# A change to a kernel

A Trainium2 kernel in raw Bass. Each change is traced through the code before it is run; then its result is given, and at the end why.

## The inputs

The reference program's inputs, by name, type and shape:

~~~text
x: float32 [2, 1024, 256]
ctx_1024: float32 [2, 64, 256]
mask_BxS2_bf1: bool [2, 64]
mask_SxS2_bk1: bool [1024, 64]
mask_BxSxS2_ik1: int32 [2, 1024, 64]
g_xattn: float32 [4]
g_ffn: float32 [4]
L0_xattn_Wq: float32 [256, 256]
L0_xattn_bq: float32 [256]
L0_xattn_Wk: float32 [256, 256]
L0_xattn_bk: float32 [256]
L0_xattn_Wv: float32 [256, 256]
L0_xattn_bv: float32 [256]
L0_xattn_Wo: float32 [256, 256]
L0_xattn_bo: float32 [256]
L0_xattn_gamma: float32 [256]
L0_xattn_beta: float32 [256]
L0_ffn_Wr: float32 [256, 8]
L0_ffn_br: float32 [8]
L0_ffn_W1: float32 [8, 256, 1024]
L0_ffn_b1: float32 [8, 1024]
L0_ffn_W2: float32 [8, 1024, 256]
L0_ffn_b2: float32 [8, 256]
L1_xattn_Wq: float32 [256, 256]
L1_xattn_bq: float32 [256]
L1_xattn_Wk: float32 [256, 256]
L1_xattn_bk: float32 [256]
L1_xattn_Wv: float32 [256, 256]
L1_xattn_bv: float32 [256]
L1_xattn_Wo: float32 [256, 256]
L1_xattn_bo: float32 [256]
L1_ffn_Wg: float32 [8, 256, 1024]
L1_ffn_Wu: float32 [8, 256, 1024]
L1_ffn_Wd: float32 [8, 1024, 256]
L2_xattn_Wq: float32 [256, 256]
L2_xattn_Wk: float32 [256, 256]
L2_xattn_Wv: float32 [256, 256]
L2_xattn_wq_h: float32 [256, 16]
L2_xattn_bq_h: float32 [16]
L2_xattn_wk_h: float32 [256, 16]
L2_xattn_bk_h: float32 [16]
L2_xattn_wv_h: float32 [256, 16]
L2_xattn_bv_h: float32 [16]
L2_xattn_Wo: float32 [256, 256]
L2_ffn_router_w: float32 [8, 256]
L2_ffn_w1: float32 [8, 256, 1024]
L2_ffn_b1: float32 [8, 1024]
L2_ffn_w2: float32 [8, 1024, 256]
L2_ffn_b2: float32 [8, 256]
L3_xattn_wq_kernel: float32 [256, 256]
L3_xattn_wq_bias: float32 [256]
L3_xattn_wk_kernel: float32 [256, 256]
L3_xattn_wk_bias: float32 [256]
L3_xattn_wv_kernel: float32 [256, 256]
L3_xattn_wv_bias: float32 [256]
L3_xattn_wo_kernel: float32 [256, 256]
L3_xattn_wo_bias: float32 [256]
L3_ffn_gate_w: float32 [256, 8]
L3_ffn_gate_b: float32 [8]
L3_ffn_w1: float32 [8, 256, 1024]
L3_ffn_b1: float32 [8, 1024]
L3_ffn_w2: float32 [8, 1024, 256]
L3_ffn_b2: float32 [8, 256]
~~~

## The kernel

This version passes the check below. Parts that the changes do not touch are left out, as marked.

~~~python
from contextlib import ExitStack
import numpy as np
import concourse.bass as bass
from concourse import mybir
ALU = mybir.AluOpType
ACT = mybir.ActivationFunctionType
AX = mybir.AxisListType
F32 = mybir.dt.float32
F32R = mybir.dt.float32r
BF16 = mybir.dt.bfloat16
U8 = mybir.dt.uint8
I32 = mybir.dt.int32
U32 = mybir.dt.uint32
P = 128
B, SEQ, D = 2, 1024, 256
S2 = 64
T = B * SEQ
NT = T // P
TB = NT // B
KD = D // P
GROUP = 4
GT = GROUP * P
NG = NT // GROUP
H, HD = 16, 16
HC = P // HD
# ... lines 26 to 30 left out
E = 8
# ... lines 32 to 62 left out
def build(nc, a, out, subs):
    with ExitStack() as ctx:
        def sb(name, shape, dt=F32, stack=ctx):
            return stack.enter_context(nc.sbuf_tensor(name, shape, dt))
        def sem(name):
            return ctx.enter_context(nc.semaphore(name))
        xs = sb("xs", [P, NT, D])
        lnx = sb("lnx", [P, NT, D])
        xT = sb("xT", [P, KD, T])
# ... lines 72 to 82 left out
        ctxT = sb("ctxT", [P, KD, P])
# ... lines 84 to 86 left out
        bcol = sb("bcol", [P, 4])
        mask8 = sb("mask8", [P, TB, S2], U8)
        wat = sb("wat", [P, 4, KD, D])
# ... lines 90 to 93 left out
        ps = ctx.enter_context(nc.psum_tensor("ps", [P, 8, 512], F32))
# ... lines 95 to 125 left out
        xflat = xT[:, :, :].rearrange("p k t -> p (k t)")
# ... lines 127 to 131 left out
        with ExitStack() as attn_mem:
# ... lines 133 to 143 left out
            kblk = sb("kblk", [P, B, KD, HC, S2], stack=mha_mem)
            vblk = sb("vblk", [P, B, PAIRS, VC], stack=mha_mem)
            hones = sb("hones", [P, 2, HD], stack=mha_mem)
            kt = sb("kt", [P, KD, P], stack=mha_mem)
            qt = sb("qt", [P, 2, KD, P], stack=mha_mem)
# ... lines 149 to 201 left out
        in_ctx, in_gate = sem("in_ctx"), sem("in_gate")
        in_x = [sem(f"in_x{g}") for g in range(NG)]
        in_wat, in_bias, in_mask = sem("in_wat"), sem("in_bias"), sem("in_mask")
        const_done, gates_done = sem("const_done"), sem("gates_done")
        ctx_tr, ctxT_done = sem("ctx_tr"), sem("ctxT_done")
        bn_done, var_done, std_done, ln_done = sem("bn_done"), sem("var_done"), sem("std_done"), sem("ln_done")
        tr_done, xt_done, xl_done = sem("tr_done"), sem("xt_done"), sem("xl_done")
        x_done, link_s = sem("x_done"), sem("link_s")
        a0_kv, a0_kmin, a0_kexp, a0_k, a0_kvcopy = (
            sem(f"a0_{n}") for n in ("kv", "kmin", "kexp", "k", "kvcopy"))
        a0_q, a0_r, a0_add, a0_den, a0_bo, a0_num, a0_o, a0_proj, a0_res, a0_beta, a0_xb, a0_gam, std_ln = (
            sem(f"a0_{n}") for n in
            ("q", "r", "add", "den", "bo", "num", "o", "proj", "res", "beta", "xb", "gam", "ln"))
        w_in = [sem(f"w_in{q}") for q in range(4)]
        w_hi, w_lo = sem("w_hi"), sem("w_lo")
        f_up, f_hi, f_lo, f_used, f_back = (sem(f"f_{n}") for n in ("up", "hi", "lo", "used", "back"))
        p_raw = [sem("p_raw0"), sem("p_raw1")]
        p_wsum, p_whi, p_wup, p_wdown = (sem(f"p_{n}") for n in ("wsum", "whi", "wup", "wdown"))
# ... lines 220 to 227 stand in the diff
        in_moe = sem("in_moe")
        r_logits, r_sub, r_exp, r_mask, r_rank, r_idx = (sem(f"r_{n}") for n in ("logits", "sub", "exp", "mask", "rank", "idx"))
        nmr_done = sem("nmr_done")
        r_lt, r_lc, wr_zero = (sem(f"r_{n}") for n in ("lt", "lc", "wr"))
        r_item, r_code, r_hot, r_tok, ln_kept = sem("r_item"), sem("r_code"), sem("r_hot"), sem("r_tok"), sem("ln_kept")
        x_tr, x_hi, x_lo, y_out, y_tr, y_copied = (
            sem(n) for n in ("x_tr", "x_hi", "x_lo", "y_out", "y_tr", "y_copied"))
        m_act, y_half = sem("m_act"), sem("y_half")
        sum_set, w_ready, w_kept = sem("sum_set"), sem("w_ready"), sem("w_kept")
        w_got = [sem("w_got0"), sem("w_got1")]
        x_in = [sem("x_in0"), sem("x_in1")]
        y_st = [sem("y_st0"), sem("y_st1")]
        fetched = [sem(f"fetched{g}") for g in range(NG)]
        a2_w, a2_wc, a2_kv, a2_kvb, a2_mask, a2_pool, in_a2 = (sem(f"a2_{n}") for n in ("w", "wc", "kv", "kvb", "mask", "pool", "in"))
        a2_q, a2_qc, a2_s, a2_min, a2_max, a2_sub, a2_exp, a2_ptr, a2_pt, a2_av, a2_rs, a2_oh, a2_tr, a2_ot, a2_proj = (
            sem(f"a2_{n}") for n in ("q", "qc", "s", "min", "max", "sub", "exp", "ptr", "pt", "av", "rs", "oh", "tr", "ot", "proj"))
# ... lines 244 to 247 left out
        def x_block(kj, tp):
            k, j = int(kj[0]) - 1, int(kj[1]) - 1
            return xT[:, k, (2 * tp + j) * GT:(2 * tp + j + 1) * GT]
# ... lines 251 to 275 left out
        COUNTS = {f"ffn{l}": (4 * ITEMS[l], ITEMS[l], ITEMS[l] * FC, ITEMS[l]) for l in ITEMS}
# ... lines 277 to 287 left out
        MOE = [l for l in (0, 2, 3) if f"ffn{l}" in subs]
        FETCHED, MC, ROW_MOVES, HOT, W_MOVES = {}, {}, {}, {}, {}
        for l in MOE:
            before = [b for b in MOE if b < l]
            MC[f"ffn{l}"] = sum(ITEMS[b] * FC for b in before)
# ... lines 293 to 297 left out
        WAT = {layer: i + 1 for i, layer in enumerate(l for l in (0, 1, 2, 3) if f"attn{l}" in subs)}
        MASKS = {layer: i + 1 for i, layer in enumerate(l for l in (1, 2, 3) if f"attn{l}" in subs)}
        N = {name: i for i, name in enumerate(subs)}
        X = [NT * sum(name not in ("ffn0", "ffn2", "ffn3") for name in subs[:i]) for i in range(len(subs) + 1)]
        @block.sync
        def _(sp):
# ... lines 304 to 318 left out
            def expert_weights(layer, e, u, pieces=range(4)):
                w1, w2 = a[f"L{layer}_w1"], a[f"L{layer}_w2"]
                for q in pieces:
                    sp.wait_ge(w_lo, PIECES[f"ffn{layer}"] + 4 * u + q + 1)
# ... lines 323 to 327 left out
            def keep_tokens(layer):
                for g in range(NG):
                    sp.wait_ge(ln_done, NT * N[f"ffn{layer}"] + GROUP * (g + 1))
# ... lines 331 to 336 left out
            def moe(layer):
                items, tiles = ITEMS[layer], IR[layer] // P
                def expert_of(e):
                    return sp.value_load(item_expert[0:1, bass.ds(e, 1)], min_val=0, max_val=E - 1) if layer == 0 else e
# ... lines 341 to 351 left out
            def load_wat(n):
                if n > 0:
                    before = max(l for l in range(n) if f"attn{l}" in N)
                    sp.wait_ge(x_done, X[N[f"attn{before}"] + 1])
                for i in range(4):
                    sp.dma_start(wat[:, i, :, :], a[f"attn{n}"][i].rearrange("(k p) e -> p k e", p=P)).then_inc(in_wat, 16)
# ... lines 358 to 364 left out
            def load_vectors(layer):
# ... lines 366 to 369 left out
                for i, v in enumerate(("bq", "bk")):
                    sp.dma_start(bcol[:, KD * i:KD * (i + 1)], a[f"L{layer}_{v}"]).then_inc(in_bias, 16)
# ... lines 372 to 415 left out
            for layer in (2, 3):
                if f"ffn{layer}" in N:
                    sp.wait_ge(w_lo, PRIMED + PIECES[f"ffn{layer}"])
# ... lines 419 to 424 left out
                if f"ffn{layer}" in N:
# ... lines 426 to 429 left out
        def _(pool):
# ... lines 431 to 437 left out
            pool.affine_select(out=ident[:, :], in_=ident[:, :], compare_op=ALU.not_equal, fill=1.0,
                               base=0, pattern=[[-1, P]], channel_multiplier=1).then_inc(const_done, 1)
            pool.affine_select(out=hmask[:, :], in_=hmask[:, :], compare_op=ALU.is_ge, fill=0.0,
                               base=0, pattern=[[-HD, HC]], channel_multiplier=1).then_inc(const_done, 1)
            pool.wait_ge(const_done, 8)
            pool.affine_select(out=hmask[:, :], in_=hmask[:, :], compare_op=ALU.is_ge, fill=0.0,
                               base=HD - 1, pattern=[[HD, HC]], channel_multiplier=-1).then_inc(const_done, 1)
# ... lines 445 to 447 left out
            pool.iota(desc[:, :], pattern=[[-1, E]], base=E, channel_multiplier=0, allow_small_or_imprecise_dtypes=True).then_inc(const_done, 1)
            pool.iota(first_row[:, :], pattern=[[SLOTS, E]], base=-1, channel_multiplier=0, allow_small_or_imprecise_dtypes=True).then_inc(const_done, 1)
            pool.iota(steps[:, :], pattern=[[IR[0], E]], base=0, channel_multiplier=0, allow_small_or_imprecise_dtypes=True).then_inc(const_done, 1)
            pool.iota(item_no[:, :], pattern=[[1, NT]], base=0, channel_multiplier=0, allow_small_or_imprecise_dtypes=True).then_inc(const_done, 1)
            pool.iota(lane[:, :], pattern=[[1, P]], base=0, channel_multiplier=0).then_inc(const_done, 1)
            pool.iota(tile_no[:, :], pattern=[[1, MAX_TILES]], base=0, channel_multiplier=0).then_inc(const_done, 1)
            pool.iota(token_code[:, :, :].rearrange("p c t -> p (c t)"), pattern=[[P, 2 * NT]], base=-2 * T, channel_multiplier=0, allow_small_or_imprecise_dtypes=True).then_inc(const_done, 1)
            pool.iota(own_lane[:, :], pattern=[[0, 1]], base=0, channel_multiplier=1, allow_small_or_imprecise_dtypes=True).then_inc(const_done, 1)
            pool.iota(spare_row[:, :].rearrange("p (r c) -> p r c", r=SPARE), pattern=[[0, SPARE], [P, SPARE]], base=T, channel_multiplier=1, allow_small_or_imprecise_dtypes=True).then_inc(const_done, 1)
            pool.wait_ge(const_done, 20)
            pool.memset(steps[:, 0:1], -1.0).then_inc(const_done, 1)
            pool.affine_select(out=tri[:, :], in_=tri[:, :], compare_op=ALU.is_ge, fill=0.0,
                               base=0, pattern=[[1, P]], channel_multiplier=-1).then_inc(const_done, 1)
# ... lines 461 to 473 left out
                pool.tensor_tensor(xs[:, i, :], xs[:, i, :], brow0[:, 4, :], ALU.add).then_inc(a0_xb, 1)
            for i in range(NT):
                if i % GROUP == 0:
                    pool.wait_ge(tr_done, i // GROUP + 1)
                pool.tensor_tensor(lnx[:, i, :], lnx[:, i, :], brow0[:, 2, :], ALU.add).then_inc(a0_bo, 1)
            for s in range(1, NG):
                pool.wait_ge(a0_r, 5 * (s + 1))
                pool.wait_ge(a0_add, s)
                pool.tensor_tensor(q_pos[:, s % 2, :, :], q_pos[:, s % 2, :, :], q_neg[:, s % 2, :, :], ALU.add).then_inc(a0_add, 1)
            def tables(layer, m):
                name = f"ffn{layer - 1}"
                pool.memset(vblk[:, :, :, :], 0.0).then_inc(m_tab, 1)
                pool.memset(hones[:, :, :], 0.0).then_inc(m_tab, 1)
                pool.wait_ge(m_tab, 6 * m + 2)
                for r in range(2):
                    pool.memset(hones[r * S2:(r + 1) * S2, r, :], 1.0).then_inc(m_tab, 1)
# ... lines 490 to 495 stand in the diff
            def mha(layer, m, n):
                pool.wait_ge(m_bo, (NT + 1) * m + 1)
                def subtract(i, j):
                    pool.wait_ge(m_max, NT * m + i + 1)
                    pool.tensor_tensor(sc[:, j, :, :], sc[:, j, :, :], smax[:, j, :].unsqueeze(2).to_broadcast([P, H, S2]),
                                       ALU.subtract).then_inc(m_sub, 1)
                def output_bias(i):
                    pool.tensor_tensor(xs[:, i, :], xs[:, i, :], brow[:, 2, :], ALU.add).then_inc(m_bo, 1)
                for j in range(2):
                    subtract(j, j)
                pool.wait_ge(ln_done, NT * (n + 1))
                for j in range(2):
                    output_bias(j)
                for i in range(2, NT, 2):
                    for j in range(2):
                        subtract(i + j, j)
# ... lines 512 to 553 left out
            def moe(layer):
                name = f"ffn{layer}"
# ... lines 556 to 559 left out
                def gather(e):
                    if e >= 2:
                        pool.wait_ge(x_tr, EXPERTS[name] + e - 1)
                    for j in range(tiles):
                        pool.indirect_dma_start(out=x_row[:, e % 2, j, :], out_offset=None, in_=x_tok,
                                                in_offset=bass.IndirectOffsetOnAxis(ap=x_idx[:, e * tiles + j:e * tiles + j + 1], axis=0),
                                                bounds_check=T - 1, oob_is_err=False).then_inc(x_in[e % 2], 16)
                def weigh_slots(e):
                    if e >= 2:
                        pool.wait_ge(w_got[e % 2], 16 * (W_MOVES[layer][e % 2] + tiles * (e // 2)))
                    for j in range(tiles):
                        at = slice(e * tiles + j, e * tiles + j + 1)
                        pool.indirect_dma_start(out=w_slot[:, at], out_offset=None, in_=w_tok[layer].rearrange("p (k o) -> (p k) o", o=1),
                                                in_offset=bass.IndirectOffsetOnAxis(ap=w_idx[:, at], axis=0),
                                                bounds_check=2 * T - 1, oob_is_err=False).then_inc(w_got[e % 2], 16)
                def scatter(e):
# ... lines 576 to 581 left out
                    for j in range(tiles):
                        pool.indirect_dma_start(out=x_sum[layer],
                                                out_offset=bass.IndirectOffsetOnAxis(ap=sum_idx[:, e * tiles + j:e * tiles + j + 1], axis=0),
# ... lines 585 to 594 left out
                pool.dma_start(w_tok[layer], r_w[:, :, :].rearrange("p c t -> p (c t)")).then_inc(w_kept, 16)
                pool.wait_ge(w_kept, 16 * (ADDED.index(layer) + 1))
                for e in range(items):
                    low = on_pool and e + 1 < items
                    if low:
                        lower(e + 1, 0)
                    if e + 2 < items:
                        gather(e + 2)
                    weigh_slots(e)
                    if low:
                        lower(e + 1, 1)
                        lower(e + 1, 2)
                    if e > 0:
                        scatter(e - 1)
                    if low:
                        lower(e + 1, 3)
# ... lines 611 to 616 stand in the diff
                mha(1, 0, N["attn1"])
            if "ffn1" in N:
                ffn1(N["ffn1"])
            if "attn2" in N:
                pool.wait_ge(p_up, 12 * 2 * UNITS)
                for r in range(2):
                    pool.tensor_copy(ctxD[:, :, :, r, :], ctxT[:, :, :].rearrange("p k (b s) -> p k b s", b=B)).then_inc(a2_pool, 1)
                pool.memset(vh[:, :, HD:HD + 1], 1.0).then_inc(a2_pool, 1)
            if "ffn2" in N:
                moe(2)
            if "attn3" in N:
                mha(3, 1, N["attn3"])
            if "ffn3" in N:
                moe(3)
        @block.tensor
        def _(pe):
            def mm(out_, lhsT, rhs, start, stop):
                return pe.matmul(out_, lhsT, rhs, start=start, stop=stop)
            filler = ident[:, :].bitcast(BF16)
            def fill(bank, count):
                for _ in range(count):
                    pe.matmul(ps[:, bank, 0:2 * P], filler[:, 0:P], filler, start=True, stop=True)
# ... lines 639 to 652 left out
            def turn_group(n, g):
                banks = TURN_BANK[n][g % 2]
                pe.wait_ge(ln_done, NT * n + GROUP * (g + 1))
                if g >= 2:
                    pe.wait_ge(xt_done, NG * n + g - 1)
                for t in range(GROUP):
                    for k in range(KD):
                        last = pe.transpose(ps[:, banks[k], t * P:(t + 1) * P],
                                            lnx[:, g * GROUP + t, k * P:(k + 1) * P], ident[:, :])
                last.then_inc(tr_done, 1)
            def logits_group(layer, n, g):
# ... lines 664 to 668 left out
                for k in range(KD):
                    for t in range(GROUP):
                        i = g * GROUP + t
                        last = mm(ps[t * ER:(t + 1) * ER, 5 if g % 2 == 0 else 4 if n == 1 else 6, g * P:(g + 1) * P], wr[:, layer, k, :], xT[:, k, i * P:(i + 1) * P], k == 0, k == KD - 1)
# ... lines 673 to 678 left out
            def logits_step(layer, n, g):
# ... lines 680 to 682 left out
                if g == NG - 1:
                    fill(3 if n == 1 else 7, 6)
# ... lines 685 to 690 left out
            fill(6, 28)
            def attn0():
# ... lines 693 to 701 left out
                def query(s):
                    pe.wait_ge(xt_done, s + 1)
                    if s > 0:
                        pe.wait_ge(a0_r, 5 * s - 1)
                    blk = slice(s * GT, (s + 1) * GT)
                    for c in range(KD):
                        for k in range(KD):
                            last = mm(ps[:, c, :], wat[:, 0, k, c * P:(c + 1) * P], xT[:, k, blk], k == 0, k == KD - 1)
                    last.then_inc(a0_q, 1)
                def numerator(s):
                    b = s * B // NG
                    pe.wait_ge(a0_add, s + 1)
                    for c in range(KD):
                        for k in range(KD):
                            last = mm(ps[:, 2 + c, :], kv0[:, 1 - b, k, c * P:(c + 1) * P], q_pos[:, s % 2, k, :], k == 0, k == KD - 1)
                    last.then_inc(a0_num, 1)
                def project(s):
# ... lines 719 to 721 left out
                    for t in range(GROUP):
                        o = ps[:, 4 + t // 2, (t % 2) * D:(t % 2 + 1) * D]
                        for c in range(KD):
                            last = mm(o, q_o[:, c, t * P:(t + 1) * P], wat[:, 3, c, :], c == 0, c == KD - 1)
# ... lines 726 to 728 left out
                fill(7, 8)
                pe.wait_ge(in_wat, 64)
                query(0)
                pe.wait_ge(ctxT_done, 1)
                for i in (0, 1):
                    for k in range(KD):
                        last = mm(ps[:, 6, i * D:(i + 1) * D], ctxT[:, k, :], wat[:, 1 + i, k, :], k == 0, k == KD - 1)
# ... lines 736 to 738 left out
                fill(7, 10)
                query(1)
                pe.wait_ge(a0_k, 2)
                for b in range(B):
                    r = slice(b * S2, (b + 1) * S2)
                    for k in range(KD):
                        mm(ps[:, 7 - b, k * D:(k + 1) * D], k0[r, k * P:(k + 1) * P], v0[r, :], True, True)
                pe.wait_ge(xt_done, NG)
                for b in range(B):
                    r = slice(b * S2, (b + 1) * S2)
                    for k in range(KD):
                        last = mm(ps[:, 4 + b, k:k + 1], k0[r, k * P:(k + 1) * P], ones[r, :], True, True)
                last.then_inc(a0_num, 1)
                pe.wait_ge(in_bias, bias_at[0])
                pe.wait_ge(a0_kvcopy, 2)
                for s in range(NG):
                    numerator(s)
                    if s + 2 < NG:
                        query(s + 2)
                    fill(7, A0_FILLS[s])
                    project(s)
                for g in range(NG):
                    if g >= 2:
                        fill(3, 20)
                    turn_group(1, g)
                    if g > 0:
                        logits_step(0, 1, g - 1)
                logits_step(0, 1, NG - 1)
            attn0()
# ... lines 768 to 787 stand in the diff
                        pe.wait_ge(m_min, base + i)
                    for c in range(KD):
                        for k in range(KD):
                            last = mm(ps[:, 0, c * P:(c + 1) * P], wat[:, 0, k, c * P:(c + 1) * P], xT[:, k, bass.ts(i, P)], k == 0, k == KD - 1)
                    last.then_inc(m_q, 1)
                def scores(i, first=False):
                    pe.wait_ge(m_qt, 2 * (base + i + 1))
                    if not first:
                        pe.wait_ge(m_min, base + i)
                    for c in range(KD):
                        for r in range(STRIPS):
                            d = slice(r * SP_ROWS, (r + 1) * SP_ROWS)
                            last = mm(ps[:, r, D + c * P:D + (c + 1) * P], qt[d, 0, c, :],
                                      kblk[d, i // TB, c, r * SP_HEADS:(r + 1) * SP_HEADS, :], True, True)
                            if c == KD - 1:
                                last.then_inc(m_s, 1)
                def turn_probs(i, j):
                    pe.wait_ge(m_exp, base + i + 1)
                    for q in range(PAIRS):
                        last = pe.transpose(ps[:, 4 + q // 4, (q % 4) * P:(q % 4 + 1) * P], sc[:, j, 2 * q:2 * q + 2, :], ident[:, :])
                    last.then_inc(m_ptr, 1)
                def values(i):
                    pe.wait_ge(m_pt, 2 * (base + i + 1))
                    for c in range(KD):
                        for w, at in ((vblk[:, i // TB, c * (PAIRS // KD):(c + 1) * (PAIRS // KD), :], 0), (None, D)):
                            for j in range(PAIRS // KD):
                                q = j // SP_PAIRS * (KD * SP_PAIRS) + c * SP_PAIRS + j % SP_PAIRS
                                rows = slice(j * VC, (j + 1) * VC)
                                last = mm(ps[rows, 6, at + c * P:at + (c + 1) * P], hones[:, :, :] if w is None else w[:, j, :], pt[:, q, :], True, True)
                    last.then_inc(m_av, 1)
                def output(i):
                    pe.wait_ge(m_ot, base + i + 1)
                    if n > 0 or not isinstance(i, int) or i > 0:
                        pe.wait_ge(x_done, X[n] + i)
                    for c in range(KD):
                        last = mm(ps[:, 7, 0:D], ot[:, c, :], wat[:, 3, c, :], c == 0, c == KD - 1)
                    last.then_inc(m_proj, 1)
                def step(i, j, first=False, ahead=True):
                    if ahead:
                        query(i + 2)
                    else:
                        pe.wait_ge(m_min, base + NT)
                        fill(0, 6)
                    turn_probs(i, j)
                    if not ahead:
                        fill(0, 6)
                    if ahead:
                        scores(i + 2)
                    if not first:
                        output(i - 1)
# ... lines 838 to 850 stand in the diff
                step(0, 0, first=True)
                for i in range(1, NT - 2):
                    step(i, i % 2)
                step(NT - 2, 0, ahead=False)
                step(NT - 1, 1, ahead=False)
                fill(0, 6)
                output(NT - 1)
                fill(0, 26)
            def ffn1(n):
                turn_norm(n, wide=True)
                GA, GB, GC, UA, UB, UC = range(6)
                BANK = {1: (GA, UA), 6: (GA, UA), 7: (GA, UA), 4: (GA, UA), 2: (GB, UB), 5: (GC, UC), 3: (GC, UC)}
                def product(m, i, z, tp, fresh):
                    w_op, x_op = PRODUCTS[i]
                    o, w = ps[:, BANK[i][m], :], W_OPS[w_op]
                    w_hi, w_lo = pair_up[z][0][:, w, m, :], pair_up[z][1][:, w, m, :]
                    x_hi, x_lo = x_operand(0, x_op, tp), x_operand(1, x_op, tp)
                    pe.matmul(o, w_hi, x_hi, start=fresh, stop=False, skip_group_check=True)
                    pe.matmul(o, w_hi, x_lo, start=False, stop=False, skip_group_check=True)
                    pe.matmul(o, w_lo, x_hi, start=False, stop=True, skip_group_check=True).then_inc(p_early if m == 0 and i in (2, 5) else p_up, 1)
                def down(z, j, i):
                    for d in range(KD):
                        o, w = ps[:, 6 + d, :], slice(d * P, (d + 1) * P)
                        mm(o, pair_down[z][0][:, i, w], h_hi[:, 2 * i + j, :], i == 0, False)
                        mm(o, pair_down[z][0][:, i, w], h_lo[:, 2 * i + j, :], False, False)
                        last = mm(o, pair_down[z][1][:, i, w], h_hi[:, 2 * i + j, :], False, i == 1)
# ... lines 877 to 882 left out
                def group(u, z, tp, first=False, fresh_x=False, fresh_next=False, end=False):
# ... lines 884 to 888 left out
                    if first:
# ... lines 890 to 893 left out
                    if first:
                        fill(UC, 24)
                    need_x("11")
                    if not first:
# ... lines 898 to 902 left out
                    if not first:
# ... lines 904 to 908 left out
                    if not first:
                        pe.wait_ge(p_lo, 4 * G)
                    product(1, 1, z, tp, True)
                    if not first:
# ... lines 913 to 920 left out
                    if first:
                        pe.wait_ge(xt_done, NG * (n + 1))
                        fill(7, 40)
# ... lines 924 to 930 left out
                    if not first:
# ... lines 932 to 948 left out
                group(0, 0, 0, first=True, fresh_x=True, fresh_next=True)
# ... lines 950 to 960 left out
                def back(i, bank, at):
                    for d in range(KD):
                        last = pe.transpose(ps[:, bank, at * D + d * P:at * D + (d + 1) * P], xT[:, d, i * P:(i + 1) * P], ident[:, :])
# ... lines 964 to 984 left out
            def moe(layer, n):
                name = f"ffn{layer}"
# ... lines 987 to 989 left out
                fill(7, 24 if TOPK[layer] == 1 else 42)
# ... lines 991 to 1000 left out
                fill(7, {0: 44, 2: 28, 3: 42}[layer])
# ... lines 1002 to 1010 left out
                fill(4, 44)
# ... lines 1012 to 1017 left out
                def up(e, s, f, start=False):
# ... lines 1019 to 1028 left out
                    for k in range(KD):
                        mm(o, whi[:, s, k, w], xTh[:, k, tok], k == 0, False)
                        mm(o, whi[:, s, k, w], xTl[:, k, tok], False, False)
                        last = mm(o, wlo[:, s, k, w], xTh[:, k, tok], False, k == KD - 1)
# ... lines 1033 to 1071 left out
                fill(4, 10)
# ... lines 1073 to 1089 left out
            def attn2(n):
                pe.wait_ge(in_wat, 64 * WAT[2])
                pe.wait_ge(in_a2, 48)
                for i in range(3):
                    for c in range(KD):
                        for k in range(KD):
                            last = mm(ps[:, 6, (i * KD + c) * HD:(i * KD + c + 1) * HD], wat[:, i, k, c * P:(c + 1) * P],
# ... lines 1097 to 1100 left out
                for k in range(KD):
                    mm(ps[0:HD, 7, 0:P], wqkv[:, 1, k, :], ctxT[:, k, :], k == 0, k == KD - 1)
                for b in range(B):
                    for k in range(KD):
                        last = mm(ps[:, 6, b * HD:(b + 1) * HD], ctxD[:, k, b, :, :], wqkv[:, 2, k, :], k == 0, k == KD - 1)
                last.then_inc(a2_kv, 1)
                pe.wait_ge(x_done, X[n] - 2)
                fill(0, 24)
# ... lines 1109 to 1117 left out
                def query(g):
                    pe.wait_ge(xt_done, NG * n + g + 1)
                    if g >= 2:
                        pe.wait_ge(a2_qc, g - 1)
                    for k in range(KD):
                        last = mm(ps[0:HD, A2_Q[g], :], wqkv[:, 0, k, :], xT[:, k, g * GT:(g + 1) * GT], k == 0, k == KD - 1)
                    last.then_inc(a2_q, 1)
                def scores(h):
                    pe.wait_ge(a2_qc, 2 * (h + 1))
                    pe.wait_ge(a2_kvb, 3)
                    for t in range(TB):
                        i = h * TB + t
                        last = mm(ps[:, A2_S[h], t * S2:(t + 1) * S2], qhT[:, i * P:(i + 1) * P], khT[:, h, :], True, True)
                    last.then_inc(a2_s, 1)
# ... lines 1132 to 1137 left out
                def values(h):
                    pe.wait_ge(a2_pt, h + 1)
                    for q in range(PAIRS // 2):
                        for r in range(2):
                            half = slice(r * S2, (r + 1) * S2)
                            last = mm(ps[:, A2_AV[h] + r, q * (HD + 1):(q + 1) * (HD + 1)], pt[half, h * PAIRS // 2 + q, :], vh[half, h, :], True, True)
# ... lines 1144 to 1146 left out
                query(0)
                query(1)
                turn(2)
                turn(3)
                scores(0)
                query(2)
                query(3)
                fill(3, 6)
                turn_probs(0)
                scores(1)
                values(0)
                fill(0, 6)
                for i in range(NT + 1):
# ... lines 1160 to 1168 left out
                    if i > 0:
# ... lines 1170 to 1174 left out
                        mm(ps[:, A2_PROJ[(i - 1) % 2], 0:D], ot8[:, (i - 1) % 2, :], wo8[:, :], True, True).then_inc(a2_proj, 1)
                fill(7, 40)
# ... lines 1177 to 1185 left out
        def _(act):
# ... lines 1187 to 1189 left out
            act.activation(ctxT[:, :, :], ps[:, 7, 0:D].rearrange("p (k s) -> p k s", k=KD), ACT.Copy).then_inc(ctxT_done, 1)
# ... lines 1191 to 1196 left out
            def copy_group(n, g):
                act.wait_ge(tr_done, NG * n + g + 1)
                low, high = TURN_BANK[n][g % 2]
                act.activation(xT[:, :, g * GT:(g + 1) * GT], ps[:, low:high + 1, :], ACT.Copy).then_inc(xt_done, 1)
            def group_rstd(j, g):
                four = slice(g * GROUP, (g + 1) * GROUP)
                act.wait_ge(var_done, GROUP * (j + 1))
                act.activation(st_std[:, four], mv[:, four, 1], ACT.Ln, bias=eps[:, :]).then_inc(std_ln, 1)
                act.wait_ge(std_ln, j + 1)
                act.activation(st_rstd[:, four], st_std[:, four], ACT.Exp, scale=-0.5).then_inc(std_done, 1)
            def norm_rstd(n, g):
                group_rstd(norm_no(n, g), g)
            def norm_tiles(k, a, b):
                for i in range(a, b):
                    act.wait_ge(nmr_done, (NG - 1) * k + i // GROUP + 1)
                    act.activation(lnx[:, i, :], xs[:, i, :], ACT.Identity, bias=nmr[:, i:i + 1], scale=st_rstd[:, i:i + 1]).then_inc(ln_done, 1)
# ... lines 1213 to 1215 left out
            def attn0():
                def copy(g):
                    act.wait_ge(tr_done, g + 1)
                    act.activation(xT[:, :, g * GT:(g + 1) * GT], ps[:, 2 + g % 2 * 2:4 + g % 2 * 2, :], ACT.Copy).then_inc(xt_done, 1)
                def features(s):
                    act.wait_ge(a0_q, s + 1)
                    for c in range(KD):
                        act.activation(q_neg[:, s % 2, c, :], ps[:, c, :], ACT.Relu, bias=nbcol0[:, c:c + 1], scale=-1.0).then_inc(a0_r, 1)
                    for c in range(KD):
                        act.activation(q_pos[:, s % 2, c, :], ps[:, c, :], ACT.Relu, bias=bcol0[:, c:c + 1]).then_inc(a0_r, 1)
                    act.wait_ge(a0_r, 5 * s + 2)
                    act.activation(q_neg[:, s % 2, :, :], q_neg[:, s % 2, :, :], ACT.Exp, scale=-1.0).then_inc(a0_r, 1)
                def denominator(s):
# ... lines 1229 to 1232 left out
                    for c in range(KD):
                        act.activation(q_den[:, s % 2, c, :], q_pos[:, s % 2, c, :], ACT.Identity, bias=tiny[:, :],
# ... lines 1235 to 1250 left out
                copy(2)
                copy(3)
                features(1)
                act.wait_ge(a0_kvcopy, 2)
                denominator(0)
                for s in range(NG):
                    if s + 2 < NG:
                        features(s + 2)
                    if s + 1 < NG:
                        denominator(s + 1)
                    if s > 0:
                        norm_rstd(1, s - 1)
                    group_rstd(NG + 2 * s, s)
                    if s > 0:
                        norm_tiles(0, GROUP * (s - 1), GROUP * s)
                copy_group(1, 0)
# ... lines 1267 to 1273 stand in the diff
                base = NT * m
                def query(i):
                    act.wait_ge(m_q, base + i + 1)
                    for c in range(KD):
                        act.activation(qt[:, 0, c, :], ps[:, 0, c * P:(c + 1) * P], ACT.Identity, bias=bcol[:, c:c + 1]).then_inc(m_qt, 1)
                def exps(i, j):
                    act.wait_ge(m_sub, base + i + 1)
                    act.activation(sc[:, j, :, :], sc[:, j, :, :], ACT.Exp).then_inc(m_exp, 1)
                def probs(i):
                    act.wait_ge(m_ptr, base + i + 1)
                    for half in range(2):
                        act.activation(pt[:, half * 4:(half + 1) * 4, :], ps[:, 4 + half, :].rearrange("p (q t) -> p q t", q=4),
                                       ACT.Copy).then_inc(m_pt, 1)
                def inverse(i):
                    act.wait_ge(m_av, base + i + 1)
                    act.activation(rden[:, :, :], ps[:, 6, D:2 * D].rearrange("p (c t) -> p c t", c=KD), ACT.Ln).then_inc(m_ln, 1)
                    act.wait_ge(m_ln, base + i + 1)
                    act.activation(rden[:, :, :], rden[:, :, :], ACT.Exp, scale=-1.0).then_inc(m_rs, 1)
                def step(i, j, queries=True, more=True, rstds=False, norms=None):
                    if queries:
                        query(i + 2)
                    probs(i)
                    if more:
                        exps(i + 1, 1 - j)
                    if rstds:
                        for g in range(NG - 1):
                            norm_rstd(n + 1, g)
                    if norms:
                        norm_tiles(1, *norms)
                    inverse(i)
# ... lines 1304 to 1316 stand in the diff
                    step(i, 1)
                    step(i + 1, 0)
                soon = layer == 1
                step(NT - 3, 1, rstds=soon)
                step(NT - 2, 0, queries=False, norms=(0, 2) if soon else None)
                step(NT - 1, 1, queries=False, more=False, norms=(2, 6) if soon else None)
                if soon:
                    norm_tiles(1, 6, 3 * GROUP)
                    norm_rstd(n + 1, NG - 1)
            def ffn1(n):
                act.preload_act_table(ACT.Silu)
                def copy(g):
                    act.wait_ge(tr_done, NG * n + g + 1)
                    act.activation(xT[:, :, g * GT:(g + 1) * GT], ps[:, 2 * g:2 * g + 2, :], ACT.Copy).then_inc(xt_done, 1)
                def x_high(op, tp):
                    if op[0] == "T":
                        act.wait_ge(p_xsum, 4 * tp + int(op[1]))
# ... lines 1334 to 1359 left out
                def group(G, first=False, x_next=False, end=False):
                    if not first:
# ... lines 1362 to 1364 left out
                    if not first:
# ... lines 1366 to 1373 left out
                    if not first:
# ... lines 1375 to 1378 left out
                    if not first:
# ... lines 1380 to 1399 left out
                group(0, first=True, x_next=True)
# ... lines 1401 to 1412 left out
                for g in range(NG):
                    norm_rstd(n + 1, g)
            def moe(layer, n):
                name = f"ffn{layer}"
# ... lines 1417 to 1421 left out
                if layer == 0:
                    weights_upper(0, 0, 0)
                    weights_upper(0, 0, 1)
                    norm_rstd(n, NG - 1)
# ... lines 1426 to 1433 left out
                else:
                    if layer == 3:
                        for g in range(NG - 1):
                            norm_rstd(n, g)
                    weights_upper(0, 0, 0)
                    norm_rstd(n, NG - 1)
                    for q in range(1, 4):
                        weights_upper(0, 0, q)
                    for g in range(NG):
                        act.wait_ge(tr_done, NG * n + g + 1)
                        act.activation(xT[:, :, g * GT:(g + 1) * GT], ps[:, g % 2 * 2:g % 2 * 2 + 2, :], ACT.Copy).then_inc(xt_done, 1)
# ... lines 1445 to 1454 left out
                def hidden(e, f, ex, start=False):
                    c = CHUNKS[name] + e * FC + f
                    act.wait_ge(f_up, c + 1)
                    act.activation(ps[:, up_bank(layer, f), 0:cap], ps[:, up_bank(layer, f), 0:cap], func, bias=b1c[:, layer, bass.ds(ex * FC + f, 1)]).then_inc(m_act, 1)
# ... lines 1459 to 1462 left out
                def expert(e, s, start=False, end=False):
                    ex = act.value_load(item_expert[0:1, bass.ds(e, 1)], min_val=0, max_val=E - 1) if layer == 0 else e
# ... lines 1465 to 1490 left out
            def attn2(n):
                def query(g):
                    act.wait_ge(a2_q, g + 1)
                    act.activation(qhT[:, g * GT:(g + 1) * GT], ps[0:HD, A2_Q[g], :], ACT.Identity, bias=bh[:, 0:1]).then_inc(a2_qc, 1)
                def copy(g):
                    act.wait_ge(tr_done, NG * n + g + 1)
                    act.activation(xT[:, :, g * GT:(g + 1) * GT], ps[:, g % 2 * 2:g % 2 * 2 + 2, :], ACT.Copy).then_inc(xt_done, 1)
# ... lines 1498 to 1507 left out
                query(0)
                query(1)
                copy(2)
                copy(3)
                query(2)
                exps(0)
                query(3)
                probs(0)
                for i in range(NT):
# ... lines 1517 to 1524 left out
                    if i in (7, 11, 15):
                        norm_rstd(n + 1, (i - 7) // 4)
# ... lines 1527 to 1535 left out
        def _(dve):
# ... lines 1537 to 1541 left out
            def moments(g, done):
                dve.wait_ge(bn_done, done)
# ... lines 1544 to 1560 left out
            def next_stats(n, i):
                if n + 1 < len(subs):
                    dve.wait_ge(x_done, X[n] + i + 1)
                    dve.bn_stats(bn[:, i, :], xs[:, i, :]).then_inc(bn_done, 1)
            def attn0():
# ... lines 1566 to 1577 left out
                def residual(s):
# ... lines 1579 to 1583 left out
                    for i in range(s * GROUP, (s + 1) * GROUP):
                        dve.wait_ge(a0_res, i + 1)
                        dve.bn_stats(bn[:, i, :], lnx[:, i, :]).then_inc(bn_done, 1)
# ... lines 1587 to 1600 left out
                for g in range(NG):
                    dve.wait_ge(in_x[g], 16)
                    for i in range(g * GROUP, (g + 1) * GROUP):
                        dve.bn_stats(bn[:, i, :], xs[:, i, :]).then_inc(bn_done, 1)
# ... lines 1605 to 1632 left out
            def take_rows(layer, n, g):
                dve.wait_ge(fetched[g], 16 * FETCHED[layer])
                for i in range(g * GROUP, (g + 1) * GROUP):
                    dve.bn_stats(bn[:, i, :], xs[:, i, :]).then_inc(bn_done, 1)
                norm_moments(n + 1, g)
            def mha(layer, m, n):
                dve.wait_ge(m_kt, KD * (m + 1))
                for b in range(B):
                    for c in range(KD):
                        dve.tensor_tensor(kblk[:, b, c, :, :], kt[:, c, b * S2:(b + 1) * S2].unsqueeze(1).to_broadcast([P, HC, S2]),
                                          hmask[:, :].unsqueeze(2).to_broadcast([P, HC, S2]), ALU.mult).then_inc(m_kblk, 1)
                dve.wait_ge(m_kv, m + 1)
                dve.wait_ge(m_tab, 6 * m + 1)
                dve.wait_ge(in_bias, bias_at[layer])
                for b in range(B):
                    for r in range(2):
                        h = slice(r * S2, (r + 1) * S2)
                        dve.tensor_tensor(vblk[h, b, :, r * HD:(r + 1) * HD],
                                          ps[h, 5, b * D:(b + 1) * D].rearrange("p (q r d) -> p q r d", r=2, d=HD)[:, :, r, :],
                                          brow[h, 0, :].rearrange("p (q r d) -> p q r d", r=2, d=HD)[:, :, r, :],
                                          ALU.add).then_inc(m_kblk, 1)
                base = NT * m
# ... lines 1655 to 1664 left out
                def bound(i, j):
                    dve.wait_ge(m_s, STRIPS * (base + i + 1))
                    row_ = i // TB if layer == 1 else i
                    dve.tensor_tensor(sc[:, j, :, :].rearrange("p (r h) s -> p r h s", r=STRIPS),
                                      ps[:, 0:STRIPS, D:2 * D].rearrange("p r (h s) -> p r h s", s=S2),
                                      bmask[:, bass.ds(row_, 1), :].unsqueeze(1).to_broadcast([P, STRIPS, KD * SP_HEADS, S2]), ALU.min).then_inc(m_min, 1)
                def maxima(i, j):
                    dve.wait_ge(m_min, base + i + 1)
                    dve.tensor_reduce(smax[:, j, :], sc[:, j, :, :], AX.X, ALU.max).then_inc(m_max, 1)
                def heads(i):
                    dve.wait_ge(m_rs, base + i + 1)
                    dve.tensor_tensor(ot[:, :, :], ps[:, 6, 0:D].rearrange("p (c t) -> p c t", c=KD), rden[:, :, :], ALU.mult).then_inc(m_ot, 1)
                def residual(i):
                    dve.wait_ge(m_proj, base + i + 1)
# ... lines 1679 to 1681 left out
                def step(i, j, first=False, ahead=True):
# ... lines 1683 to 1685 left out
                    if not first:
                        residual(i - 1)
                    heads(i)
                    if not first:
# ... lines 1690 to 1699 left out
                step(0, 0, first=True)
# ... lines 1701 to 1722 left out
            def ffn1(n):
# ... lines 1724 to 1752 left out
                def add_up(G, tp, j, fresh=False):
                    dve.wait_ge(p_down, 2 * G + j + 1)
                    blk = slice((2 * tp + j) * GT, (2 * tp + j + 1) * GT)
                    if fresh:
                        dve.tensor_copy(xT[:, :, blk], ps[:, 6:8, :]).then_inc(p_y, 1)
                    else:
                        dve.tensor_tensor(xT[:, :, blk], xT[:, :, blk], ps[:, 6:8, :], ALU.add).then_inc(p_y, 1)
                def group(G, tp, first=False, fresh=False, x_next=False, x_now=False):
                    if not first:
# ... lines 1762 to 1766 left out
                    if not first:
# ... lines 1768 to 1780 left out
                    if not first:
# ... lines 1782 to 1790 left out
                    if not first:
# ... lines 1792 to 1809 left out
                group(0, 0, first=True, x_next=True)
# ... lines 1811 to 1835 left out
            def choose(mark, scores, top):
                link(dve.scalar_tensor_tensor(out=r_key[:, :, :], in0=scores, scalar=top, in1=per_expert(desc[:, :]), op0=ALU.is_equal, op1=ALU.mult))
# ... lines 1838 to 1856 left out
            def route(layer, nth, n, meanwhile):
# ... lines 1858 to 1884 left out
                first = first_row[:, 0:E]
# ... lines 1886 to 1888 left out
                if layer == 0:
                    first = first_rows_of_items()
# ... lines 1891 to 1893 left out
                link(dve.tensor_tensor(r_pos[:, :, :], rank, per_expert(first), ALU.add))
# ... lines 1895 to 1946 left out
            def moe(layer, n):
                name = f"ffn{layer}"
# ... lines 1949 to 1968 left out
                def output(e, s):
                    ex = dve.value_load(item_expert[0:1, bass.ds(e, 1)], min_val=0, max_val=E - 1) if layer == 0 else e
                    dve.wait_ge(f_used, CHUNKS[name] + (e + 1) * FC + 1)
                    dve.tensor_tensor(y_t[:, :, 0:cap], down_banks(layer, s),
                                      b2c[:, layer, bass.ds(ex * KD, KD)].unsqueeze(2).to_broadcast([P, KD, cap]), ALU.add).then_inc(y_out, 1)
                def output_rows(e, s):
# ... lines 1975 to 1979 left out
                    dve.tensor_tensor(y_row[:, s, 0:tiles - 1, :], two[:, 0:tiles - 1, :],
                                      w_slot[:, bass.ds(e * tiles, tiles - 1)].unsqueeze(2).to_broadcast([P, tiles - 1, D]), ALU.mult).then_inc(y_half, 1)
                    dve.wait_ge(y_half, EXPERTS[name] + e + 1)
                    dve.tensor_tensor(y_row[:, s, tiles - 1, :], last_row,
                                      w_slot[:, bass.ds(e * tiles + tiles - 1, 1)].to_broadcast([P, D]), ALU.mult).then_inc(y_copied, 1)
# ... lines 1985 to 2017 left out
            def attn2(n):
# ... lines 2019 to 2053 left out
                dve.tensor_tensor(wo8[:, :], wat[:, 3, 0, :], wat[:, 3, 1, :], ALU.add).then_inc(a2_mask, 1)
# ... lines 2055 to 2081 left out
def kernel(**inputs):
# ... lines 2083 to 2090 left out
    for layer, names in ((1, "L1_xattn_b{}"), (3, "L3_xattn_w{}_bias")):
# ... lines 2092 to 2095 left out
    for layer in (0, 1):
        arrays[f"attn{layer}"] = np.stack([arr(n).T for n in ATTN[layer]])
# ... lines 2098 to 2100 left out
    for layer, (router, w, b) in {0: ("L0_ffn_Wr", "W", "b"), 2: ("L2_ffn_router_w", "w", "b"), 3: ("L3_ffn_gate_w", "w", "b")}.items():
# ... lines 2102 to 2114 left out
~~~

## The check

Each version is built for the chip and then run in the instruction-level simulator with its race detector on. The run must end, and the outputs must be finite and agree with the reference within bounds. A version can fail by a data race, a semaphore race, a deadlock, NaN or inf, wrong values, a read of memory that it has not written, or a refusal by the build. The simulator fills memory that was never written with NaN and refuses most reads of bytes that still belong to an earlier tile.

## Change 1, to the kernel above

~~~diff
--- before.py
+++ after.py
@@ -220,8 +220,8 @@
         p_xsum, p_xhi, p_xlo = (sem(f"p_{n}") for n in ("xsum", "xhi", "xlo"))
         p_early, p_up, p_copy, p_sum, p_act, p_h, p_hi, p_lo, p_down, p_y = (
             sem(f"p_{n}") for n in ("early", "up", "copy", "sum", "act", "h", "hi", "lo", "down", "y"))
-        m_kv, m_kt, m_kblk, m_q, m_qt, m_s, m_min, m_max, m_sub, m_exp = (
-            sem(f"m_{n}") for n in ("kv", "kt", "kblk", "q", "qt", "s", "min", "max", "sub", "exp"))
+        m_k, m_kv, m_kt, m_kblk, m_q, m_qt, m_s, m_min, m_max, m_sub, m_exp = (
+            sem(f"m_{n}") for n in ("k", "kv", "kt", "kblk", "q", "qt", "s", "min", "max", "sub", "exp"))
         m_ptr, m_pt, m_av, m_ln, m_rs, m_ot, m_proj, m_bo = (
             sem(f"m_{n}") for n in ("ptr", "pt", "av", "ln", "rs", "ot", "proj", "bo"))
         m_tab = sem("m_tab")
@@ -490,6 +490,8 @@
                 pool.wait_ge(m_tab, 6 * m + 4)
                 pool.wait_ge(in_bias, bias_at[layer])
                 pool.tensor_scalar(brow[:, 2, :], brow[:, 1, :], gates[:, layer:layer + 1], None, ALU.mult).then_inc(m_bo, 1)
+            def context_twice(layer):
+                name = f"ffn{layer - 1}"
                 pool.wait_ge(f_up, CHUNKS[name] + COUNTS[name][2])
                 for r in range(2):
                     pool.tensor_copy(ctxD[:, :, :, r, :], ctxT[:, :, :].rearrange("p k (b s) -> p k b s", b=B)).then_inc(m_tab, 1)
@@ -611,6 +613,8 @@
                 if f"attn{layer + 1}" in N:
                     tables(layer + 1, layer // 2)
                 scatter(items - 1)
+                if f"attn{layer + 1}" in N:
+                    context_twice(layer + 1)
             if "ffn0" in N:
                 moe(0)
             if "attn1" in N:
@@ -768,20 +772,19 @@
             def mha(layer, m, n):
                 name = f"ffn{layer - 1}"
                 pe.wait_ge(in_wat, 64 * WAT[layer])
-                pe.wait_ge(m_tab, 6 * (m + 1))
                 for c in range(KD):
                     for k in range(KD):
-                        mm(ps[:, 4, c * P:(c + 1) * P], wat[:, 1, k, c * P:(c + 1) * P], ctxT[:, k, :], k == 0, k == KD - 1)
+                        last = mm(ps[:, 4, c * P:(c + 1) * P], wat[:, 1, k, c * P:(c + 1) * P], ctxT[:, k, :], k == 0, k == KD - 1)
+                last.then_inc(m_k, 1)
+                pe.wait_ge(m_tab, 6 * (m + 1))
                 for b in range(B):
                     for k in range(KD):
                         last = mm(ps[:, 5, b * D:(b + 1) * D], ctxD[:, k, b, :, :], wat[:, 2, k, :], k == 0, k == KD - 1)
                 last.then_inc(m_kv, 1)
-                pe.wait_ge(bn_done, NT * (n + 1) + GROUP + 2)
+                pe.wait_ge(bn_done, NT * (n + 1) + GROUP)
                 fill(0, 14)
                 pe.wait_ge(y_copied, EXPERTS[name] + ITEMS[layer - 1])
                 turn_group(n, 0)
-                pe.wait_ge(m_kblk, 8 * (m + 1))
-                pe.wait_ge(m_tab, 6 * (m + 1))
                 base = NT * m
                 def query(i, first=False):
                     if not first:
@@ -838,13 +841,13 @@
                     values(i)
                 pe.wait_ge(xt_done, NG * n + 1)
                 query(0, True)
+                pe.wait_ge(m_kblk, 8 * (m + 1))
+                turn_group(n, 1)
                 scores(0, True)
-                fill(7, 8)
-                turn_group(n, 1)
-                fill(7, 6)
+                query(1, True)
                 turn_group(n, 2)
+                fill(3, 4)
                 turn_group(n, 3)
-                query(1)
                 scores(1)
                 pe.wait_ge(xt_done, NG * (n + 1))
                 fill(7, 10)
@@ -1267,7 +1270,7 @@
                 copy_group(1, 1)
             attn0()
             def mha(layer, m, n):
-                act.wait_ge(m_kv, m + 1)
+                act.wait_ge(m_k, m + 1)
                 act.wait_ge(in_bias, bias_at[layer])
                 for c in range(KD):
                     act.activation(kt[:, c, :], ps[:, 4, c * P:(c + 1) * P], ACT.Identity, bias=bcol[:, KD + c:KD + c + 1]).then_inc(m_kt, 1)
@@ -1304,13 +1307,13 @@
                 norm_rstd(n, 0)
                 norm_rstd(n, 1)
                 copy_group(n, 0)
+                norm_rstd(n, 2)
                 query(0)
-                norm_rstd(n, 2)
+                norm_rstd(n, 3)
                 copy_group(n, 1)
-                norm_rstd(n, 3)
+                query(1)
                 copy_group(n, 2)
                 copy_group(n, 3)
-                query(1)
                 exps(0, 0)
                 step(0, 0)
                 with act.Fori(1, NT - 4, 2) as i:
~~~

### Trace

1. The hunks, in order.
 - Semaphores: adds `m_k` beside `m_kv`.
 - Pool `tables`: splits the f_up wait and the two `ctxD` copies into `context_twice(layer)`, with its own `name`.
 - Pool `moe`: calls `context_twice` after `scatter(items - 1)`.
 - PE `mha`, head: moves the `m_tab` wait below the key projection (bank 4), adds `last.then_inc(m_k, 1)`, lowers a `bn_done` threshold by 2, and drops the `m_kblk` wait and the second `m_tab` wait after `turn_group(n, 0)`.
 - PE `mha`, start: `m_kblk` wait after `query(0, True)`, `turn_group(n, 1)` before `scores(0, True)`, `query(1)` becomes `query(1, True)` directly after the scores, `fill(7, 8)` and `fill(7, 6)` leave, `fill(3, 4)` enters.
 - ACT `mha`, head: waits `m_k` instead of `m_kv`.
 - ACT `mha`, start: reorders `norm_rstd` 2 and 3, and moves `query(1)` before the copies of groups 2 and 3.

2. Counts of `m_tab`. Per call: two memsets, two memsets to 1.0, two copies, so 6. Pool waits 6m+2 and 6m+4 for its own parts; `context_twice` raises the total to 6(m+1), which PE awaits before reading `ctxD`. For m=0 that is 6, for m=1 it is 12. Could the copy be missing for some layer? Both calls stand under the same `if f"attn{layer + 1}" in N`. `name` in `context_twice` is `ffn{layer-1}`, defined there. The counts close.

3. Key projection before `m_tab`. It reads `wat`, guarded by `in_wat, 64 * WAT[layer]`, and `ctxT`, written by ACT with `ctxT_done`, which PE awaited in `attn0`. Those operands are ready. Bank 4: the old wait covered `f_up` through pool, which PE itself raises, and the `ctxD` copies preceded the last scatter, so the old wait did not carry the final `y_copied`. The printed code shows no last reader of bank 4 that only `m_tab` ordered; the bank tables of `moe` are left out.

4. `m_k`. One increment per `mha`, on the last matmul of four into bank 4. ACT waits m+1, that is 1 then 2. The Trainium skill's TensorE page says matmuls complete in program order, so all four are done. ACT reads bank 4 while PE writes bank 5: different banks. DVE still waits `m_kt`, `m_kv` and `m_tab` for its tables. This closes.

5. Later `m_kblk` wait. Readers of `kblk` are `scores`, readers of `vblk` are `values`; both follow `pe.wait_ge(m_kblk, 8 * (m + 1))`. Only `query(0, True)` moved ahead of it, reading `wat` and `xT` and writing bank 0. DVE's reads before `m_kblk` are of bank 5. No conflict there. The second `m_tab` wait repeated an earlier one.

6. Possible cycle. ACT issues copy 0, rstd 2, query 0, rstd 3, copy 1, query 1, copy 2, copy 3. PE issues query 0, turn 1, scores 0, query 1, turn 2, fill, turn 3, scores 1. Turn 1 needs `ln_done`, and g < 2 needs no `xt_done`. Scores 0 needs `m_qt` 2 from ACT query 0. Turn 2 needs `xt_done` NG·n+1 from copy 0; turn 3 needs NG·n+2 from copy 1, which stands before ACT query 1. Scores 1 needs `m_qt` 4. No cycle among printed lines. The moments and normalization order on DVE (1690 to 1699) is left out, so that side stays open.

7. The single query slot. ACT writes `qt[:, 0, c, :]` for every i. Does query 1 overwrite what scores 0 reads? ACT waits `m_q` base+2, set by the last matmul of PE query 1, issued after scores 0. By in-order completion of matmuls, scores 0 is done. In the other direction, PE query 1 rewrites bank 0 columns 0 to 255; `scores(0, True)` had waited `m_qt` ≥ 2(base+1), so ACT finished reading query 0. Both close.

8. The other reader of bank 0. `scores(0, True)` writes `ps[:, r, D + c * P:...]` for r from 0, so bank 0 columns 256 to 511, and raises `m_s` per strip. DVE `bound(0, 0)` waits `m_s` ≥ STRIPS·(base+1), then reads `ps[:, 0:STRIPS, D:2 * D]` and raises `m_min`. Does anything hold PE query 1 until that read ends? The function says `if not first: pe.wait_ge(m_min, base + i)`. In the old code query(1) waited base+1, exactly the end of bound 0. With `True` the wait is gone. Directly before it stands `scores(0, True)`, whose only wait is `m_qt`, satisfied before the scores run.

9. Values for m=0, base 0. PE: scores 0 completes, `m_s` = STRIPS, DVE starts reading bank 0, partitions 0 to 127. PE's next instruction is `mm(ps[:, 0, 0:P], ...)`, four matmuls into bank 0, same 128 partitions, with `m_min` still 0. Columns differ, yet the Trainium skill's PSUM page says a TensorE write and a VectorE read of one bank and quadrant collide even at disjoint columns, and asks for a guard by bank. No semaphore path from `m_min` 1 reaches query 1. ACT's own query 1 read of bank 0 waits only `m_q` 2, so it too is unordered with bound 0.

10. A middle trip for comparison: `step(5, 1)` calls `query(7)`, waiting `m_min` base+7, bound 6 done. In the last, `step(NT - 3, ...)`, query(NT-1) waits base+NT-1. After query 0, only the prologue's query 1 is bare.

11. `fill(3, 4)`. Fill writes `ps[:, 3, 0:256]`. Is bank 3 in the scores? The c slices are P=128 columns apart and filled by SP_HEADS·64 columns, and DVE reads all of D:2D, so SP_HEADS is 2; 16 heads = STRIPS·KD·SP_HEADS gives STRIPS = 4, though its definition is left out. Bank 3 then belongs to bound 0's read, and no `m_min` wait precedes the fill. The waits between are `ln_done` and `xt_done` in `turn_group(n, 2)`; neither is printed as implying `m_min`. The later `scores(1)` waits base+1, but after the fill. In `step`, by contrast, `fill(0, 6)` follows `pe.wait_ge(m_min, base + NT)`.

12. Turn banks after the move: `TURN_BANK` is left out. Groups 1 to 3 each keep their `xt_done` guard. The remaining fill(7, 10) follows `xt_done` NG(n+1), unchanged.

13. Ranking. Met first is the bank 0 conflict between PE query 1 and DVE bound 0 in attn1, unordered on every schedule and likely to overlap since the matmuls follow the scores at once. Then comes ACT's bank 0 read against the same bound, then the bank 3 fill. Data at distinct columns would remain right, so wrong values are less likely than a report by the race detector. The forecast is a PSUM bank race.

Verdict before the run: it fails with a data race (chance of passing: 10 in 100).

### Result

The version failed with a data race.

~~~text
PsumBankConflict: PSUM bank conflict (core 0): DVE READ(ps) and the earlier PE WRITE(ps) both use PSUM bank 0, partitions 0-31, and nothing orders them: the earlier instruction is PE instruction #2088 and engine DVE is only synchronized with PE instructions through #2084.
Prior Instruction I-2922 :  PE Matmult out=[dt.float32@ps_set+128:[[4096, 128], [1, 128]]] in=[dt.float32@xT_set+2176:[[4096, 128], [1, 128]], dt.float32@wat_set+384:[[2048, 128], [1, 128]]] start_tensor_calc=False stop_tensor_calc=True tile_size=(128, 128) tile_position=(0, 0)  update:S[m_q]++1
Current Instruction I-10918 : DVE TensorTensor wait:S[m_s]>=4 out=[dt.float32@sc_set:[[2048, 128], [1, 1024]]] in=[dt.float32@ps_set+256:[[4096, 128], [512, 4], [1, 256]], dt.float32@bmask_set:[[1024, 128], [0, 4], [0, 4], [1, 64]]] op=AluOpType.min  update:S[m_min]++1
~~~

## Trying a fix

Steps 8 and 9 found it: PE #2088, updating `m_q`, is the last matmul of `query(1, True)`; DVE's `bound(0, 0)`, waiting `m_s` >= 4, is ordered only through #2084. Restoring `query(1)`'s `m_min` wait also covers step 11's `fill(3, 4)`.

~~~diff
--- before.py
+++ after.py
@@ -845,5 +845,5 @@
                 turn_group(n, 1)
                 scores(0, True)
-                query(1, True)
+                query(1)
                 turn_group(n, 2)
                 fill(3, 4)
~~~

`query(1)` waits `m_min` base + 1, so bound 0 has finished with banks 0 to 3 before the query and `fill(3, 4)`; ACT's second query follows through `m_q`. A cycle is unlikely: scores 0 already stands ahead, and the message shows bound 0 depends on no PE instruction after #2084. The main risk is a conflict hidden until now, such as the earlier key projection into bank 4 or turn banks in attn3, whose lines are partly left out. Chance of passing: 85 in 100.

The patched version passed the check.

The run confirms that the restored wait orders `bound(0, 0)` before query 1 in the simulator; the patched version was not run on a chip. The patch cures the fault. It gives up the overlap of query 1 with that read, and turns 2 and 3 now queue behind the read too. No run tested the `fill(3, 4)` or ACT conflicts alone. That the key projection into bank 4 and the moved turns are safe rests on the run, since the bank tables are left out.

## Why change 1 failed

The deciding rule is in the message and in the PSUM page of the Trainium skill: two engines on one bank and quadrant need an order, even at disjoint columns. Before the change, `query(1)` had no `True`, so its wait for `m_min` held its matmuls until DVE had read the scores.

A chip would be exposed too (not run): per that page an overlap raises `PSUM_COLLISION` and the reader mostly gets wrong data.

The trace in hindsight. The forecast was right, and steps 8 and 9 decided it. Step 12 is false: "Groups 1 to 3 each keep their `xt_done` guard". The wait stands under `if g >= 2`, so only groups 2 and 3 have it, as step 6 itself says for g < 2. Step 13's "Data at distinct columns would remain right" does not hold on a chip, where a colliding reader mostly gets wrong data. `S[m_s]>=4` settles the STRIPS value inferred in step 11. The message names neither the ACT read of bank 0 nor the bank 3 fill; in the patched version both follow the restored `m_min` wait. Steps 3, 6 and 12 rested partly on left-out lines, as did the fill's order in step 11, since DVE's `mha` order is not fully printed.

To carry over. When a prologue call gains a flag that skips a wait, or moves behind a matmul that releases a reader, check which other engine may still use that PSUM bank in the same 32-partition quadrant with nothing to order the two, and count disjoint columns there as a conflict.
